# A change to a kernel

A Trainium2 kernel in Tile. Each change is traced through the code before it is run; then its result is given, and at the end why.

## The kernel

This version passes the check below.

~~~python
import math
from collections import defaultdict
from contextlib import ExitStack
import concourse.bass as bass
import concourse.tile as tile
from concourse import mybir
from concourse.bass import ts
from concourse.masks import make_identity
from concourse._compat import with_exitstack
F32 = mybir.dt.float32
AF = mybir.ActivationFunctionType
ALU = mybir.AluOpType
AX = mybir.AxisListType
PSUM = bass.MemoryType.PSUM
DRAM = bass.MemoryType.DRAM
P = 128
W = 512
CW = 1024
@with_exitstack
def tile_graph_attention_then_gcn(
    ctx: ExitStack,
    tc: tile.TileContext,
    x: bass.AP,
    xT: bass.AP,
    adj: bass.AP,
    adjT: bass.AP,
    wqT: bass.AP,
    wkT: bass.AP,
    wvT: bass.AP,
    bq: bass.AP,
    bk: bass.AP,
    bv: bass.AP,
    w1: bass.AP,
    b1: bass.AP,
    w2: bass.AP,
    b2: bass.AP,
    out: bass.AP,
):
    nc = tc.nc
    N, D = x.shape
    H = w1.shape[1]
    NT = N // P
    ND = D // P
    NG = N // W
    NP = NT // 2
    HW = W // 2
    NCK = N // CW
    PER = W // P
    HALF_SCALE = 0.5 / math.sqrt(D)
    EPS = 1e-5
    ctx.enter_context(tc.manual_schedule())
    const = ctx.enter_context(tc.tile_pool(name="const", bufs=1))
    dram = ctx.enter_context(tc.tile_pool(name="dram", bufs=1, space=DRAM))
    psum = ctx.enter_context(tc.tile_pool(name="psum", bufs=2, space=PSUM))
    ident = const.tile([P, P], F32, name="ident")
    ones = const.tile([P, P], F32, name="ones")
    half_t = const.tile([P, 1], F32, name="half_t")
    bq_t = const.tile([P, ND], F32, name="bq_t")
    bk_t = const.tile([P, ND], F32, name="bk_t")
    b1_t = const.tile([P, 2], F32, name="b1_t")
    t_sb = const.tile([P, NT, H], F32, name="t_sb")
    c_sb = const.tile([P, NT], F32, name="c_sb")
    c0_t = const.tile([P, 1], F32, name="c0_t")
    ub_t = const.tile([P, ND], F32, name="ub_t")
    u_d = [dram.tile([P, 7, 2, HW], F32, name=f"u_d{g}") for g in range(NG)]
    s_d = {
        (k, d): dram.tile([P, 2, 2, P], F32, name=f"s_d{k}_{d}")
        for k in range(4)
        for d in range(NG)
    }
    BLOCKS = ((0, 2), (2, 4), (4, 8), (8, 12), (12, 16))
    xs_d = {a: dram.tile([P, 4, b - a, 2 * P], F32, name=f"xs_d{a}") for a, b in BLOCKS}
    x1_d = [dram.tile([P, 2, D], F32, name=f"x1_d{i}") for i in range(NT // 2)]
    utp = ctx.enter_context(tc.tile_pool(name="utp", bufs=8, side="right"))
    att = ctx.enter_context(ExitStack())
    sap = att.enter_context(tc.tile_pool(name="sap", bufs=8, side="right"))
    accp = att.enter_context(tc.tile_pool(name="accp", bufs=1, side="right"))
    bcp = att.enter_context(tc.tile_pool(name="bcp", bufs=1, side="right"))
    small = att.enter_context(tc.tile_pool(name="small", bufs=4, side="right"))
    xnp = att.enter_context(tc.tile_pool(name="xnp", bufs=3, side="right"))
    form = ExitStack()
    mp = form.enter_context(tc.tile_pool(name="mp", bufs=1, side="right"))
    m_t = mp.tile([P, ND, D], F32, name="m_t")
    g_t = mp.tile([P, D], F32, name="g_t")
    xtp = form.enter_context(tc.tile_pool(name="xtp", bufs=2, side="right"))
    uop = form.enter_context(tc.tile_pool(name="uop", bufs=1, side="right"))
    def bank(tag, name, bufs=1):
        return psum.tile([P, W], F32, tag=tag, name=name, bufs=bufs)
    m_tags = ["m0", "m1"]
    def mbank(name):
        m_tags.append(m_tags.pop(0))
        return bank(m_tags[-1], name)
    S1, S2, S3, S4, A11, A12, A22 = range(7)
    B11, B21, B22, T1, T2, T3, T4 = range(7)
    B12 = T4
    OPERANDS = {1: (A11, B11), 2: (A12, B21), 3: (S4, B22), 4: (A22, T4), 5: (S1, T1),
                6: (S2, T2), 7: (S3, T3)}
    ORDER = (1, 2, 6, 7, 5, 4, 3)
    UT, UO, XTS, SA, S, XN, CB, MB, MACC, LACC, O, OT, RL, XR, T = ({} for _ in range(15))
    def load_xts(b):
        XTS[b] = xtp.tile([P, ND, W], F32, tag="xt", name=f"xt{b}")
        nc.sync.dma_start(XTS[b], xT[:, ts(b, W)].rearrange("(c p) i -> p c i", p=P))
    def u_products(b):
        ps = {}
        def one(o, c):
            def go():
                if c == 0:
                    ps[o] = bank("o", f"psu{b}_{o}", 4)
                nc.tensor.matmul(
                    ps[o], m_t[:, c, ts(o, P)], XTS[b][:, c, :], start=c == 0, stop=c == ND - 1
                )
                if c == ND - 1:
                    if o == 0:
                        if b:
                            UO[b] = uop.tile([P, 7, 2, HW], F32, tag="ut", name=f"uo{b}")
                        else:
                            for k in ORDER:
                                new_operand(0, k)
                    pair = (B11, B12) if o < 2 else (B21, B22)
                    if b:
                        to = UO[b][:, pair[0] : pair[1] + 1 : pair[1] - pair[0], o % 2, :]
                        todo = [(to, ps[o].rearrange("p (h i) -> p h i", h=2))]
                    else:
                        todo = [
                            (UT[0, pair[h]][:, o % 2, :], ps[o][:, ts(h, HW)]) for h in range(2)
                        ]
                    for to, src in todo:
                        nc.scalar.activation(
                            to, src, AF.Identity, bias=ub_t[:, o : o + 1], scale=HALF_SCALE
                        )
                    if o == ND - 1:
                        if b:
                            combine_u(nc.gpsimd, {k: UO[b][:, k] for k in range(7)})
                            nc.gpsimd.dma_start(u_d[b], UO[b])
                        else:
                            combine_u(nc.vector, {k: UT[0, k] for k in range(7)})
            return go
        return [one(o, c) for o in range(ND) for c in range(ND)]
    def combine_u(eng, ut):
        for out_, a, b_ in ((T1, B12, B11), (T2, B22, T1), (T3, B22, B12), (T4, B21, T2)):
            eng.tensor_tensor(ut[out_], ut[a], ut[b_], ALU.subtract)
    def new_operand(g, k):
        b = OPERANDS[k][1]
        UT[g, b] = utp.tile([P, 2, HW], F32, tag="ut", name=f"ut{g}_{b}")
        return b
    def load_operand(g, k):
        b = new_operand(g, k)
        nc.sync.dma_start(UT[g, b], u_d[g][:, b])
    PLAIN = {A11: (0, 0), A12: (2, 0), A22: (2, 1)}
    def plain(d, a):
        c, t = PLAIN[a]
        return XTS[d].rearrange("p c (t a j) -> p c t a j", t=2, j=P)[:, c : c + 2, t]
    def form_s(d):
        a11, a12, a22 = (plain(d, a) for a in (A11, A12, A22))
        a21 = XTS[d].rearrange("p c (t a j) -> p c t a j", t=2, j=P)[:, 0:2, 1]
        for a in (A11, A12, A22):
            SA[0, d, a] = plain(d, a)
        for a in (S1, S2, S3, S4):
            SA[0, d, a] = sap.tile([P, 2, 2, P], F32, tag="sa", name=f"sa0_{d}_{a}")
        s1, s2, s3, s4 = (SA[0, d, a] for a in (S1, S2, S3, S4))
        tt = nc.vector.tensor_tensor
        return [
            lambda: tt(s1, a21, a22, ALU.add),
            lambda: tt(s2, s1, a11, ALU.subtract),
            lambda: tt(s3, a11, a21, ALU.subtract),
            lambda: tt(s4, a12, s2, ALU.subtract),
        ]
    def store_s(d):
        for a in (S1, S2, S3, S4):
            nc.sync.dma_start(s_d[a, d], SA[0, d, a])
    def load_s(g, d, k):
        a = OPERANDS[k][0]
        SA[g, d, a] = sap.tile([P, 2, 2, P], F32, tag="sa", name=f"sa{g}_{d}_{a}")
        if a in PLAIN:
            c, t = PLAIN[a]
            src = xT[c * P : (c + 2) * P, d * W + t * 2 * P : d * W + (t + 1) * 2 * P]
            nc.sync.dma_start(
                SA[g, d, a].rearrange("p c a j -> p c (a j)"),
                src.rearrange("(c p) i -> p c i", p=P),
            )
        else:
            nc.sync.dma_start(SA[g, d, a], s_d[a, d])
    def sum_x(q):
        w = t_sb[:, ts(q % 3, 8), :].rearrange("p (a b) c -> p a (b c)", a=4)
        a11, a21, a12, a22 = (w[:, k] for k in range(4))
        nc.sync.dma_start(
            w.rearrange("p (t a) c -> p t (a c)", t=2),
            x[ts(q // 2, W), :].rearrange("(t j p) d -> j p t d", p=P, t=2)[q % 2],
        )
        def row_part(r):
            if q >= PER // 2:
                row_parts(q // 2 * PER + q % 2 + 2 * r, w[:, 2 * r : 2 * r + 2].rearrange("p a d -> p (a d)"))
        def add():
            tt = nc.gpsimd.tensor_tensor
            tt(a22, a21, a22, ALU.add)
            tt(a21, a21, a11, ALU.subtract)
            tt(a11, a22, a11, ALU.subtract)
            tt(a12, a12, a11, ALU.subtract)
        def store():
            a = max(a for a, _ in BLOCKS if a <= q)
            nc.gpsimd.dma_start(xs_d[a][:, :, q - a, :], w)
        T["sum_x", q] = row_part, add, store
    def begin_scores(g, d):
        S[g, d] = adjp.tile([P, 2, 2, W], F32, tag="adj", name=f"s{g}_{d}")
        s = S[g, d].rearrange("p t j i -> p (t j) i")
        nc.scalar.copy(s, CB[g].unsqueeze(1).to_broadcast([P, 4, W]))
    def add_scores(g, d):
        s = S[g, d].rearrange("p t j i -> p (t j) i")
        nc.gpsimd.dma_start(
            s,
            adjT[ts(d, 4 * P), ts(g, W)].rearrange("(t p) i -> p t i", p=P),
            accum_op=ALU.add,
        )
    def pair(g, q):
        return S[g, q // 2][:, :, q % 2]
    def spread(col, name):
        dg = sap.tile([P, PER, P], F32, tag="sa", name=f"diag{name}")
        nc.vector.tensor_tensor(
            dg,
            ident.unsqueeze(1).to_broadcast([P, PER, P]),
            col.unsqueeze(2).to_broadcast([P, PER, P]),
            ALU.mult,
        )
        T["diag", name] = dg
    def in_every_row(name, into):
        dg = T.pop(("diag", name))
        ps = mbank(f"bc{name}")
        nc.tensor.matmul(ps, ones, dg.rearrange("p r i -> p (r i)"), start=True, stop=True)
        nc.scalar.copy(into, ps)
    def load_rows(g):
        XR[g] = rowp.tile([P, PER, D], F32, tag="xr", name=f"xr{g}")
        nc.sync.dma_start(XR[g], x[ts(g, W), :].rearrange("(r p) d -> p r d", p=P))
    def row_parts(i, xr):
        product = t_sb[:, 24 : 24 + PER, :].rearrange("p a b -> p (a b)")
        nc.vector.scalar_tensor_tensor(
            product, xr, 1.0, g_t, ALU.mult, ALU.mult, accum_out=c_sb[:, i : i + 1]
        )
    def add_c0(g):
        c = c_sb[:, ts(g, PER)]
        nc.vector.tensor_scalar(c, c, c0_t, None, ALU.add)
        spread(c, f"c{g}")
    def row_consts(g):
        CB[g] = bcp.tile([P, W], F32, tag="cb", name=f"cb{g}")
        in_every_row(f"c{g}", CB[g])
    def qk(g, d, k, j):
        if k == 1 and j == 0:
            T["X"] = bank("x", f"X{g}_{d}")
        if k in (2, 7) and j == 0:
            T["Y"] = bank("y", f"Y{g}_{d}_{k}")
        a, b = OPERANDS[k]
        for c in range(2):
            nc.tensor.matmul(
                T["X" if k in (1, 6, 5, 3) else "Y"][:, ts(j, HW)],
                SA[g, d, a][:, c, j, :],
                UT[g, b][:, c, :],
                start=k in (1, 2, 7) and j == 0 and c == 0,
                stop=c == 1,
                skip_group_check=True,
            )
    def qk_read(g, d, k):
        ps = T["X" if k in (1, 6, 5, 3) else "Y"].rearrange("p (j i) -> p j i", j=2)
        h, i = {1: (0, 0), 2: (0, 0), 6: (1, 0), 7: (1, 1), 5: (1, 1), 4: (1, 0), 3: (0, 1)}[k]
        ck = S[g, d][:, h, :, ts(i, HW)]
        nc.vector.tensor_tensor(ck, ps, ck, ALU.add)
    def new_max(g, q, h):
        ck = pair(g, q)
        if q == 0:
            if h == 0:
                MACC[g] = accp.tile([P, W], F32, tag="macc", name=f"macc{g}")
                nc.vector.tensor_tensor(MACC[g], ck[:, 0, :], ck[:, 1, :], ALU.max)
        else:
            nc.vector.tensor_tensor(MACC[g], MACC[g], ck[:, h, :], ALU.max)
    def turn(acc, name):
        ps = mbank(name)
        for r in range(PER):
            nc.tensor.transpose(ps[:, ts(r, P)], acc[:, ts(r, P)], ident)
        return ps.rearrange("p (r j) -> p r j", j=P)
    def turn_max(g):
        ps = turn(MACC[g], f"mt{g}")
        m = small.tile([P, PER], F32, tag="m", name=f"m{g}")
        nc.vector.tensor_reduce(m, ps, AX.X, ALU.max)
        spread(m, f"m{g}")
    def spread_max(g):
        MB[g] = bcp.tile([P, W], F32, tag="mb", name=f"mb{g}")
        in_every_row(f"m{g}", MB[g])
    def shift(g, q, h):
        ck = pair(g, q)[:, h, :]
        nc.vector.tensor_tensor(ck, ck, MB[g], ALU.subtract)
    def exps(g, q):
        ck = pair(g, q)
        nc.scalar.activation(ck, ck, AF.Exp, scale=2.0)
    def sums(g, q):
        ck = pair(g, q)
        if q == 0:
            LACC[g] = accp.tile([P, W], F32, tag="lacc", name=f"lacc{g}")
            nc.gpsimd.tensor_tensor(LACC[g], ck[:, 0, :], ck[:, 1, :], ALU.add)
        else:
            for h in range(2):
                nc.gpsimd.tensor_tensor(LACC[g], LACC[g], ck[:, h, :], ALU.add)
    PHASES = [(g, a, b, k) for g in range(NG) for a, b in BLOCKS for k in ORDER]
    def load_x(n):
        g, a, b, k = PHASES[n]
        pool = xnp2 if n % 4 == 3 else xnp
        XN[n] = pool.tile([P, b - a, 2 * P], F32, tag="xn", name=f"xn{n}")
        plain = {1: (0, 0), 2: (1, 0), 4: (1, 1)}
        if k in plain:
            t, f = plain[k]
            src = x.rearrange("(d t j p) f -> t p d j f", p=P, t=2, j=2)[t]
            for d in range(a // 2, b // 2):
                nc.sync.dma_start(
                    XN[n][:, 2 * d - a : 2 * d - a + 2], src[:, d, :, ts(f, 2 * P)]
                )
        else:
            nc.sync.dma_start(XN[n], xs_d[a][:, {6: 0, 7: 1, 3: 2, 5: 3}[k]])
    def quarters(g, q):
        ck = pair(g, q)
        return ck[:, 0, :HW], ck[:, 0, HW:], ck[:, 1, :HW], ck[:, 1, HW:]
    def px_t2(g, q):
        b11, b12, _, b22 = quarters(g, q)
        nc.gpsimd.tensor_tensor(b12, b12, b11, ALU.subtract)
        nc.gpsimd.tensor_tensor(b12, b22, b12, ALU.subtract)
    def px_t34(g, q):
        b = pair(g, q)[:, :, :HW]
        t2 = pair(g, q)[:, 0, HW:].unsqueeze(1).to_broadcast([P, 2, HW])
        nc.vector.tensor_tensor(b, b, t2, ALU.subtract)
    def px_t1(g, q):
        _, t2, _, b22 = quarters(g, q)
        nc.vector.tensor_tensor(t2, b22, t2, ALU.subtract)
    px_reads = []
    def px_read(g, first, k):
        letter = "PX" if k in (1, 6, 5, 3) else "PY"
        ps = T[letter].rearrange("p (f i) -> p f i", f=2)
        f, i = {1: (0, 0), 2: (0, 0), 6: (1, 0), 7: (1, 1), 5: (1, 1), 4: (1, 0), 3: (0, 1)}[k]
        to = OT[g][:, 2 * f : 2 * f + 2, ts(i, HW)]
        def go():
            if first and k in (1, 6, 7, 3):
                nc.scalar.copy(to, ps)
            else:
                nc.vector.tensor_tensor(to, ps, to, ALU.add)
        px_reads.append((letter, go))
    def read_px(letters=("PX", "PY")):
        for one in list(px_reads):
            if one[0] in letters:
                px_reads.remove(one)
                one[1]()
    PX_US = 0.43
    def px_items(g):
        def one(n, q, f):
            _, a, b, k = PHASES[n]
            def go():
                if q == a and f == 0:
                    if n + 3 < len(PHASES):
                        load_x(n + 3)
                    if k in (6, 5, 3, 4):
                        read_px(("PY",) if k == 4 else ("PX",))
                    if k == 1 and a == 0:
                        OT[g] = rowp.tile([P, ND, W], F32, tag="ot", name=f"ot{g}")
                    if k in (1, 2, 7):
                        T["PX" if k == 1 else "PY"] = bank("o", f"p{n}", 4)
                begins = k in (1, 2, 7) and q == a
                nc.tensor.matmul(
                    T["PX" if k in (1, 6, 5, 3) else "PY"][:, ts(f, HW)],
                    XN[n][:, q - a, ts(f, P)],
                    quarters(g, q)[{1: 0, 2: 2, 6: 1, 7: 0, 5: 1, 4: 2, 3: 3}[k]],
                    start=begins and f == 0,
                    stop=q == b - 1,
                    skip_group_check=True,
                )
                if f == 1:
                    if k == 6:
                        px_t34(g, q)
                    if k == 7:
                        px_t1(g, q)
                    if q == b - 1:
                        px_read(g, a == 0, k)
            return PX_US, go
        return [
            one(n, q, f)
            for n, (g_, a, b, k) in enumerate(PHASES)
            if g_ == g
            for q in range(a, b)
            for f in range(2)
        ]
    def row_sums(g):
        ps = turn(LACC[g], f"l{g}")
        l = small.tile([P, PER], F32, tag="l", name=f"l{g}")
        nc.vector.tensor_reduce(l, ps, AX.X, ALU.add)
        RL[g] = small.tile([P, PER], F32, tag="rl", name=f"rl{g}")
        nc.vector.reciprocal(RL[g], l)
    def add_bv(g):
        xr = XR[g]
        for r in range(PER):
            nc.gpsimd.tensor_tensor(xr[:, r, :], xr[:, r, :], bv_t, ALU.add)
    def norm_stats(pool, r):
        stats = pool.tile([P, nc.vector.BN_STATS_DIM], F32, tag="stats", name="stats")
        nc.vector.bn_stats(stats, r)
        mv = pool.tile([P, nc.vector.BN_AGGR_DIM], F32, tag="mv", name="mv")
        nc.vector.bn_aggr(mv, stats)
        rstd = pool.tile([P, 1], F32, tag="rstd", name="rstd")
        nc.gpsimd.tensor_scalar(rstd, mv[:, 1:2], EPS, None, ALU.add)
        nc.gpsimd.tensor_tensor(rstd, rstd, half_t, ALU.pow)
        shift = pool.tile([P, 1], F32, tag="shift", name="shift")
        nc.gpsimd.tensor_scalar(shift, mv[:, 0:1], rstd, -1.0, ALU.mult, ALU.mult)
        return shift, rstd
    def norm_apply(r, shift, rstd):
        nc.scalar.activation(r, r, AF.Identity, bias=shift, scale=rstd)
    def layer_norm(pool, r):
        norm_apply(r, *norm_stats(pool, r))
    def rows_out(g, r, c):
        if c == 0 and r == 0:
            read_px()
        if c == 0:
            T["ro"] = mbank(f"x1_{g}_{r}")
        ps = T["ro"]
        nc.tensor.matmul(
            ps, OT[g][:, c, ts(r, P)], wv_t[:, c, :], start=c == 0, stop=c == ND - 1
        )
        if c == ND - 1:
            xr = XR[g][:, r, :]
            nc.vector.scalar_tensor_tensor(xr, ps, RL[g][:, r : r + 1], xr, ALU.mult, ALU.add)
            T["norm", g, r] = norm_stats(small, xr)
    def rows_norm(g, r):
        norm_apply(XR[g][:, r, :], *T.pop(("norm", g, r)))
    def add_b2(g, r):
        xb = sap.tile([P, D], F32, tag="sa", name=f"xb{g}_{r}")
        nc.gpsimd.tensor_tensor(xb, XR[g][:, r, :], b2_t, ALU.add)
        i = g * PER + r
        nc.gpsimd.dma_start(x1_d[i // 2][:, i % 2], xb)
    def project(g, r):
        ps = mbank(f"x1ps{g}_{r}")
        for c in range(ND):
            nc.tensor.transpose(ps[:, ts(c, P)], XR[g][:, r, ts(c, P)], ident)
        x1t = rowp.tile([P, ND, P], F32, tag="x1t", name=f"x1t{g}_{r}")
        nc.scalar.copy(x1t.rearrange("p c i -> p (c i)"), ps)
        T["x1t", g, r] = x1t
    def project2(g, r):
        x1t = T.pop(("x1t", g, r))
        ps = mbank(f"tps{g}_{r}")
        for c in range(ND):
            nc.tensor.matmul(
                ps[:, :H], x1t[:, c, :], w1_t[:, c, :], start=c == 0, stop=c == ND - 1
            )
        nc.vector.tensor_copy(t_sb[:, g * PER + r, :], ps[:, :H])
    def row_items(g, between):
        def item(us, f, *args):
            return us, lambda: f(*args)
        def out(r):
            return [item(0.86, rows_out, g, r, c) for c in range(ND)]
        def norm(r):
            return [item(0, rows_norm, g, r), item(0, add_b2, g, r)]
        def pro(r):
            return [item(0.44, project, g, r)]
        def pro2(r):
            return [item(0.9, project2, g, r)]
        w = between
        return [
            *out(0), *out(1), *norm(0), *out(2), *norm(1), *out(3), *norm(2), *w(2), *pro(0),
            *norm(3), *w(2), *pro(1), *w(2), *pro2(0), *w(2), *pro(2), *w(2), *pro2(1), *w(2),
            *pro(3), *w(2), *pro2(2), *w(4), *pro2(3),
        ]
    with tc.tile_pool(name="wqk", bufs=1) as wp:
        wk_t = wp.tile([P, ND, D], F32, name="wk_t")
        wq_t = wp.tile([P, ND, D], F32, name="wq_t")
        wk_n = wp.tile([P, ND, D], F32, name="wk_n")
        wq_n = wp.tile([P, ND, D], F32, name="wq_n")
        bq_r = wp.tile([P, W], F32, name="bq_r")
        bk_r = wp.tile([P, W], F32, name="bk_r")
        g_c = wp.tile([P, ND], F32, name="g_c")
        nc.scalar.dma_start(bk_t, bk)
        nc.scalar.dma_start(bq_t, bq)
        for w_t, wT in ((wq_t, wqT), (wk_t, wkT)):
            for o in range(2):
                nc.sync.dma_start(
                    w_t[:, :, ts(o, D // 2)],
                    wT.rearrange("(c p) o -> p c o", p=P)[:, :, ts(o, D // 2)],
                )
        make_identity(nc, ident)
        nc.gpsimd.memset(ones, 1.0)
        nc.gpsimd.memset(half_t, -0.5)
        load_xts(0)
        rows0 = t_sb[:, : PER * PER, :].rearrange("p (r a) b -> p r (a b)", r=PER)
        nc.sync.dma_start(rows0, x[:W, :].rearrange("(r p) d -> p r d", p=P))
        load_xts(1)
        for i in range(4):
            nc.gpsimd.dma_start(
                b1_t[ts(i // 2, H // 2), i % 2 : i % 2 + 1], b1[ts(i % 2, H // 2), :]
            )
        def evict(n, out_, in_):
            if n % 2:
                nc.vector.tensor_copy(out_, in_)
            else:
                nc.scalar.copy(out_, in_)
        def times(w_t, b_r, into):
            product = t_sb[:, 24 : 24 + PER, :].rearrange("p a b -> p (a b)")
            for c in range(into.shape[1]):
                nc.vector.scalar_tensor_tensor(
                    product,
                    w_t[:, c, :],
                    HALF_SCALE,
                    b_r,
                    ALU.mult,
                    ALU.mult,
                    accum_out=into[:, c : c + 1],
                )
        for name, b_t, b_r in (("bk", bk_t, bk_r), ("bq", bq_t, bq_r)):
            spread(b_t, name)
            in_every_row(name, b_r)
        for w_t, w_n in ((wq_t, wq_n), (wk_t, wk_n)):
            for o in range(ND):
                ps = bank("o", f"psw{o}", 4)
                for c in range(ND):
                    nc.tensor.transpose(ps[:, ts(c, P)], w_t[:, c, ts(o, P)], ident)
                evict(o, w_n[:, o, :], ps)
        times(wq_t, bk_r, g_c)
        spread(g_c, "g")
        times(wk_t, bq_r, ub_t)
        for a in range(ND):
            ps = bank("o", f"psm{a}", 4)
            for o in range(ND):
                nc.tensor.matmul(
                    ps, wq_n[:, o, ts(a, P)], wk_n[:, o, :], start=o == 0, stop=o == ND - 1
                )
            evict(a, m_t[:, a, :], ps)
            if a == 1:
                in_every_row("g", g_t)
                times(bq_r.unsqueeze(1), bk_r, c0_t)
                for r in range(PER):
                    row_parts(r, rows0[:, r, :])
                add_c0(0)
    SLOTS = 12
    adjp = ctx.enter_context(tc.tile_pool(name="adjp", bufs=SLOTS))
    first = u_products(0)
    for f in first[:ND]:
        f()
    row_consts(0)
    begin_scores(0, 0)
    add_scores(0, 0)
    for f in form_s(0):
        f()
    for f in first[ND:]:
        f()
    hooks = defaultdict(list)
    def at(unit, n, f, *args):
        n += unit * len(ORDER)
        hooks[n // len(ORDER), n % len(ORDER)].append(lambda: f(*args))
    def run(unit, n):
        for f in hooks.pop((unit, n), ()):
            f()
    work = {}
    work[0] = 11, [(0.86, f) for g in range(1, 6) for f in u_products(g)]
    work[11] = 7, [(0.86, f) for g in range(6, NG) for f in u_products(g)]
    for g in range(2, NG):
        at(max((g - 1) * ND * ND // 7 - 1, 0), 0, load_xts, g)
    formed = {}
    for d in range(NG):
        if d:
            at(2 * d - 2, 4, lambda d: formed.update({d: form_s(d)}), d)
            for n in range(4):
                at(2 * d - 2, 4 + 3 * n, lambda d, n: formed[d][n](), d, n)
        at(2 * d, 1, store_s, d)
    for q in range(NP):
        at(max(q - 1, 0), 0, sum_x, q)
        for r in range(2):
            at(q, 3 + 2 * r, lambda q, r: T["sum_x", q][0](r), q, r)
        at(q, 6, lambda q: T["sum_x", q][1](), q)
        at(q + 1, 2, lambda q: T["sum_x", q][2](), q)
    HH = H // 2
    ST = {}
    def left(src, a, q):
        t, h = {A11: (0, 0), A12: (1, 0), A22: (1, 1)}[a]
        return src[:, 2 * q + t, ts(h, HH)]
    def sums_of(src, into, half, qa, qb):
        if qa == half:
            for a in (S1, S2, S3, S4):
                into[a, half] = utp.tile([P, 2, HW], F32, tag="ut", name=f"st{len(into)}")
        v = src.rearrange("p (q t) (g h) -> p t g q h", t=2, g=2)[:, :, :, qa:qb]
        a11, a21, a12, a22 = (v[:, t, h] for t in range(2) for h in range(2))
        s1, s2, s3, s4 = (
            into[a, half].rearrange("p c (q h) -> p (c q) h", h=HH)[:, qa - half : qb - half]
            for a in (S1, S2, S3, S4)
        )
        tt = nc.gpsimd.tensor_tensor
        tt(s1, a21, a22, ALU.add)
        tt(s2, s1, a11, ALU.subtract)
        tt(s3, a11, a21, ALU.subtract)
        tt(s4, a12, s2, ALU.subtract)
    def sum_t(half, qa, qb):
        sums_of(t_sb, ST, half, qa, qb)
    ORDER1 = (1, 2, 6, 5, 7, 4, 3)
    BANKS = {1: "x", 2: "y", 6: "o", 5: "o", 7: "o", 4: "o", 3: "m0"}
    loads = []
    UNITS = []
    parts = []
    blocks = [(0, 0, 512), (0, 2048, 512), (1, 0, 512), (1, 2048, 256)]
    for n, (_, i0, w) in enumerate(blocks):
        pairs = 512 // w
        for q in range(0, NP, pairs):
            UNITS.append((n, q, pairs))
            for s in range(2):
                if pairs == 1:
                    loads.append((2 * q * P, 2, i0 + s * 2 * w, 2 * w))
                else:
                    loads.append((2 * (q + s) * P, 2, i0, 4 * w))
    i0 = 2048 + 1024
    for cols in (W, W // 2, W // 2):
        parts.append((i0, cols, len(loads)))
        per = 2048 // cols
        loads += [(j * P, per, i0, cols) for j in range(0, NT, per)]
        i0 += cols
    assert i0 == N
    CK, TT, BK = {}, {}, {}
    def load_to(u):
        while len(CK) < min(2 * u + 2, len(loads)):
            j, tiles, i, cols = loads[len(CK)]
            ck = adjp.tile([P, tiles, cols], F32, tag="adj", name=f"ck{len(CK)}")
            nc.sync.dma_start(
                ck, adjT[j : j + tiles * P, i : i + cols].rearrange("(t p) i -> p t i", p=P)
            )
            CK[len(CK)] = ck
    def right(u, i, half, b):
        pairs = UNITS[u][2]
        w = 512 // pairs
        m, s = (2 * u + half, 0) if pairs == 1 else (2 * u + i, half)
        if b in (T1, T3, T2):
            return TT[m][:, (T1, T3, T2).index(b), ts(s, w)]
        t, h = {B11: (0, 0), T4: (0, 1), B21: (1, 0), B22: (1, 1)}[b]
        return CK[m].rearrange("p t (s h w) -> p t s h w", h=2, w=w)[:, t, s, h]
    def b_side(u):
        def views(m):
            w = 512 // UNITS[u][2]
            v = CK[m].rearrange("p t (s h w) -> p t h s w", h=2, w=w)
            return v, TT[m].rearrange("p k (s w) -> p k s w", w=w)
        def t13(m):
            TT[m] = adjp.tile([P, 3, W], F32, tag="adj", name=f"tt{m}")
            v, t = views(m)
            nc.vector.tensor_tensor(t[:, :2], v[:, :, 1], v[:, 0], ALU.subtract)
        def t2(m):
            v, t = views(m)
            nc.vector.tensor_tensor(t[:, 2], v[:, 1, 1], t[:, 0], ALU.subtract)
        def t4(m):
            v, t = views(m)
            nc.vector.tensor_tensor(v[:, 0, 1], v[:, 1, 0], t[:, 2], ALU.subtract)
        return [lambda f=f, m=m: f(m) for f in (t13, t2, t4) for m in (2 * u, 2 * u + 1)]
    def open_block(n):
        w = blocks[n][2]
        BK[n] = {
            k: bank(BANKS[k], f"b{n}_{k}", 4 if BANKS[k] == "o" else 1)[:, :w] for k in (1, 2)
        }
    def product(u, k):
        n, q0, pairs = UNITS[u]
        if k not in BK[n]:
            w = blocks[n][2]
            BK[n][k] = bank(BANKS[k], f"b{n}_{k}", 4 if BANKS[k] == "o" else 1)[:, :w]
        src, sums = (h_sb, SH) if blocks[n][0] else (t_sb, ST)
        a, b = OPERANDS[k]
        for i in range(pairs):
            q = q0 + i
            if a in (A11, A12, A22):
                lhs = left(src, a, q)
            else:
                lhs = sums[a, q // 8 * 8].rearrange("p c (q h) -> p (c q) h", h=HH)[:, q % 8]
            for half in range(2):
                nc.tensor.matmul(
                    BK[n][k][ts(half, HH)],
                    lhs,
                    right(u, i, half, b),
                    start=q == 0,
                    stop=q == NP - 1,
                )
    def strassen(n, beside, done=()):
        w = blocks[n][2]
        mine = [u for u, (b, _, _) in enumerate(UNITS) if b == n]
        if n not in BK:
            open_block(n)
        def post(k):
            add = lambda to, a: nc.vector.tensor_tensor(to, BK[n][k], a, ALU.add)
            if k == 1:
                C[n] = [
                    pools[1].tile([P, 2 * w], F32, tag=c, name=f"{c}{n}", padded_shape=[P, 2 * W])
                    for c in ("cl", "ch")
                ]
            c11, c12, c21, c22 = (c[:, ts(i, w)] for c in C[n] for i in range(2))
            if k == 1:
                nc.scalar.copy(c21, BK[n][k])
            elif k == 2:
                add(c11, c21)
            elif k == 6:
                add(c21, c21)
            elif k == 5:
                add(c12, c21)
            elif k == 7:
                add(c22, c12)
                add(c21, c21)
            elif k == 4:
                add(c21, c21)
            else:
                add(c12, c12)
        for u in mine:
            load_to(u + 2)
            ahead = b_side(u + 1) if u + 1 < len(UNITS) else []
            for s, k in enumerate(ORDER1):
                if s < len(ahead):
                    ahead[s]()
                for f in beside.pop(7 * (u - mine[0]) + s, ()):
                    f()
                if (u, k) not in done:
                    product(u, k)
                if u == mine[-1]:
                    post(k)
        assert not beside
    C, SH, pools = {}, {}, []
    spare = [(u, k) for u in range(3) for k in (1, 2)]
    EARLY, MID, LATE = (1, 2, 4), (2, 4, 6), (3, 5, 6)
    PREP = [
        (1, LATE), (2, EARLY), (2, LATE), (3, MID), (4, EARLY), (4, LATE), (5, EARLY), (5, LATE),
        (6, MID), (7, MID), (8, EARLY), (8, LATE), (9, MID), (10, MID), (11, MID), (12, MID),
    ]
    for n in range(NG * NG * len(ORDER)):
        (g, d), k = divmod(n // len(ORDER), NG), ORDER[n % len(ORDER)]
        if g:
            unit, place = divmod(2 * (n - 5), len(ORDER))
            at(unit, place, load_s, g, d, k)
    for g in range(NG):
        s0 = g * NP
        s1 = s0 + NP
        if g:
            for n, k in enumerate(ORDER):
                at(s0 - 2 + (2 * n + 1) // 7, (2 * n + 1) % 7, load_operand, g, k)
            at(s0 - 2, 1, add_c0, g)
            at(s0 - 2, 3, row_consts, g)
        for q in range(NP):
            d, j = divmod(q, 2)
            if (g or d) and j == 0:
                at(s0 + q - 2, 4, begin_scores, g, d)
                at(s0 + q - 2, 5, add_scores, g, d)
            for h in range(2):
                n = 1 + 3 * (2 * j + h) if d < NP // 2 - 1 else 2 * j + h
                at(s0 + 2 * d + 2 + n // 7, n % 7, new_max, g, q, h)
            unit, (n0, n1, n2) = PREP[q]
            at(s1 + unit, n0, shift, g, q, 0)
            at(s1 + unit, n1, shift, g, q, 1)
            at(s1 + unit, n1, exps, g, q)
            at(s1 + unit, n2, sums, g, q)
            at(s1 + unit, n2, px_t2, g, q)
        at(s1, 5, turn_max, g)
        at(s1 + 1, 1, spread_max, g)
        if g < NG - 1:
            at(s1 + 13, 4, row_sums, g)
        at(s1 + 14, 0, load_rows, g)
        at(s1 + 15, 0, add_bv, g)
        px = px_items(g)
        if g == NG - 1:
            for n, (u, k) in enumerate(spare):
                px.insert((8, 14, 20, 26, 90, 150)[n], (0.86, lambda u=u, k=k: product(u, k)))
        if g:
            px.reverse()
            by = 3 if g == NG - 1 else 1
            items = row_items(g - 1, lambda n: [px.pop() for _ in range(n * by)])
            work[s1 + 1] = NP, items + px[::-1]
        else:
            work[s1 + 3] = NP - 2, px
    at(NP + 2, 3, load_x, 0)
    at(NP + 2, 4, load_x, 1)
    at(NP + 2, 5, load_x, 2)
    last_unit = (NG + 1) * NP + 1
    at(last_unit - 5, 0, lambda: [sum_t(0, 0, 8), sum_t(8, 8, 14)])
    at(NG * NP + 1, 0, load_to, 1)
    at(NG * NP + 7, 0, load_to, 2)
    for s_, f in enumerate(b_side(0)):
        at(last_unit - 4, 2 * s_, f)
    at(NG * NP + 1, 0, open_block, 0)
    todo, per_gap, owed = [], 0.0, 0.0
    for unit in range(last_unit):
        if unit == NP + 2:
            form.close()
            wvp = att.enter_context(tc.tile_pool(name="wvp", bufs=1, side="right"))
            bv_t = wvp.tile([P, D], F32, name="bv_t")
            b2_t = wvp.tile([P, D], F32, name="b2_t")
            wv_t = wvp.tile([P, ND, D], F32, name="wv_t")
            w1_t = wvp.tile([P, ND, H], F32, name="w1_t")
            rowp = att.enter_context(tc.tile_pool(name="rows", bufs=1, side="right"))
            xnp2 = att.enter_context(tc.tile_pool(name="xnp2", bufs=1, side="right"))
        if unit == NP + 6:
            nc.sync.dma_start(wv_t, wvT.rearrange("(c p) o -> p c o", p=P))
            nc.sync.dma_start(w1_t, w1.rearrange("(c p) h -> p c h", p=P))
            nc.sync.dma_start(bv_t, bv.to_broadcast([P, D]))
            nc.sync.dma_start(b2_t, b2.to_broadcast([P, D]))
        if unit in work:
            assert not todo
            units, todo = work.pop(unit)
            per_gap, owed = sum(us for us, _ in todo) / (units * len(ORDER)), 0.0
        for n in range(len(ORDER)):
            run(unit, n)
            g, place = divmod(unit * len(ORDER) + n, NP * len(ORDER))
            d, place = divmod(place, 2 * len(ORDER))
            k, j = ORDER[place // 2], place % 2
            ready = len(px_reads)
            if g < NG:
                qk(g, d, k, j)
                if j == 1:
                    qk_read(g, d, k)
            for _ in range(ready):
                px_reads.pop(0)[1]()
            owed += per_gap
            while todo and owed > 0.2:
                us, f = todo.pop(0)
                owed -= us
                f()
    assert not todo and not work
    assert not hooks
    g = NG - 1
    beside = defaultdict(list)
    def put(n, f, *args):
        beside[n].append(lambda: f(*args))
    m_tags[:] = ["m1"]
    put(3, read_px)
    put(3, row_sums, g)
    for r in range(PER):
        for c in range(ND):
            put(9 + 6 * r, rows_out, g, r, c)
        put(14 + 6 * r, rows_norm, g, r)
        put(14 + 6 * r, add_b2, g, r)
        put(35 + 6 * r, project, g, r)
        put(38 + 6 * r, project2, g, r)
    put(60, sum_t, 8, 14, 16)
    def last_pools():
        att.close()
        return [
            ctx.enter_context(tc.tile_pool(name=name, bufs=bufs, side="right"))
            for name, bufs in (("hp", 1), ("cp", 1), ("yp", 4), ("rows1", 6), ("small1", 4))
        ]
    put(61, lambda: pools.extend(last_pools()))
    strassen(0, beside, spare)
    hp, _, yp, rowp, small = pools
    h_sb = hp.tile([P, NT, H], F32, name="h_sb")
    w2_t = hp.tile([H, D], F32, name="w2_t")
    nc.gpsimd.dma_start(w2_t, w2)
    def relu(cs):
        for h, c in enumerate(cs):
            nc.scalar.activation(c, c, AF.Relu, bias=b1_t[:, h : h + 1])
    def h_rows(n, c, h, g):
        ps = mbank(f"hps{n}_{h}_{g}")
        for k in range(4):
            nc.tensor.transpose(ps[:, ts(k, P)], c[:, ts(4 * g + k, P)], ident)
        to = h_sb[:, ts(n, NT // 2), :].rearrange("p (s r) c -> p s r c", s=2)
        nc.scalar.copy(
            to[:, :, ts(g, 4), ts(h, HH)], ps.rearrange("p (r s c) -> p s r c", s=2, c=HH)
        )
    def beside_h(n, c, late):
        put(0, relu, c)
        for i in range(4):
            put(8 + 3 * i, h_rows, n, c[i // 2], i // 2, i % 2)
        put(late, sums_of, h_sb, SH, 8 * n, 8 * n, 8 * n + 8)
    beside_h(0, C[0], 58)
    strassen(1, beside)
    beside_h(1, C[1], 19)
    strassen(2, beside)
    XP, pending = {}, []
    def load_pair(i):
        if i < NT // 2:
            XP[i] = rowp.tile([P, 2, D], F32, tag="x1", name=f"xp{i}")
            nc.gpsimd.dma_start(XP[i], x1_d[i])
    def out_row(uT, i):
        if i % 2 == 0:
            load_pair(i // 2 + 4)
        ps = mbank(f"ops{i}")
        nc.tensor.matmul(ps, uT, w2_t, start=True, stop=True)
        y = XP[i // 2][:, i % 2]
        nc.vector.tensor_tensor(y, ps, y, ALU.add)
        layer_norm(small, y)
        nc.scalar.dma_start(out[ts(i, P), :], y)
    def rows_of(n, cs):
        _, i0, w = blocks[n]
        for s in range(2):
            y = yp.tile([P, 2 * w], F32, tag="y", name=f"y{n}_{s}", padded_shape=[P, 1024])
            for h, c in enumerate(cs):
                nc.scalar.dma_start(y[ts(h, HH)], c[ts(s, HH)])
            for r in range(2 * w // P):
                pending.append((y[:, ts(r, P)], i0 // P + s * (2 * w // P) + r))
    def some_rows(n):
        for _ in range(min(n, len(pending))):
            out_row(*pending.pop(0))
    put(0, rows_of, 2, C[2])
    for i in range(4):
        put(1, load_pair, i)
    for n in range(18, 54, 6):
        put(n, some_rows, 1)
    strassen(3, beside)
    m_tags[:] = ["m0", "m1"]
    for n, (i0, cols, ld) in enumerate(parts):
        acc = bank("o", f"acce{n}", 4)[:, :cols]
        per = 2048 // cols
        for j in range(NT):
            if j % (2 * per) == 0:
                load_to((ld + j // per) // 2 + 5)
            if n == 0 and j == 0:
                rows_of(3, C[3])
            if j % (2, 5, 10)[n] == (1, 3, 4)[n]:
                some_rows(1)
            nc.tensor.matmul(
                acc,
                h_sb[:, j, :],
                CK[ld + j // per][:, j % per, :],
                start=j == 0,
                stop=j == NT - 1,
            )
        uT = yp.tile([P, cols], F32, tag="y", name=f"uTe{n}", padded_shape=[P, 1024])
        nc.vector.tensor_copy(uT, acc)
        pending += [(uT[:, ts(r, P)], i0 // P + r) for r in range(cols // P)]
    some_rows(len(pending))
def kernel(**inputs):
    import numpy as np
    import concourse.bacc as bacc
    from concourse.bass_utils import run_bass_kernel_spmd
    a = {n: np.asarray(v) for n, v in inputs.items()}
    x, adj = a["x"], a["adj"]
    def columns(b):
        return b.reshape(-1, P).T
    laid_out = {
        "x": x,
        "xT": x.T,
        "adj": adj,
        "adjT": adj.T,
        "wqT": a["L0_gnn_Wq"].T,
        "wkT": a["L0_gnn_Wk"].T,
        "wvT": a["L0_gnn_Wv"].T,
        "bq": columns(a["L0_gnn_bq"]),
        "bk": columns(a["L0_gnn_bk"]),
        "bv": a["L0_gnn_bv"].reshape(1, -1),
        "w1": a["L1_gnn_W1"],
        "b1": a["L1_gnn_b1"].reshape(-1, 1),
        "w2": a["L1_gnn_W2"],
        "b2": a["L1_gnn_b2"].reshape(1, -1),
    }
    nc = bacc.Bacc("TRN2", target_bir_lowering=False, num_devices=1)
    arrays, args = {}, {}
    for name, v in laid_out.items():
        v = np.ascontiguousarray(v)
        arrays[f"in_{name}_dram"] = v
        args[name] = nc.dram_tensor(
            f"in_{name}_dram", v.shape, mybir.dt.from_np(v.dtype), kind="ExternalInput"
        ).ap()
    args["out"] = nc.dram_tensor("out_0_dram", x.shape, F32, kind="ExternalOutput").ap()
    with tile.TileContext(nc) as tc:
        tile_graph_attention_then_gcn(tc, **args)
    r = run_bass_kernel_spmd(nc, [arrays], core_ids=[0])
    return r.results[0]["out_0_dram"]
~~~

## The check

Each version is built for the chip and then run in the instruction-level simulator with its race detector on. The run must end, and the outputs must be finite and agree with the reference within bounds. A version can fail by a data race, a semaphore race, a deadlock, NaN or inf, wrong values, a read of memory that it has not written, or a refusal by the build. The simulator fills memory that was never written with NaN and refuses most reads of bytes that still belong to an earlier tile. Tile gives a tile its slot at its first write; tiles of one tag take their slots in the order in which the code first writes them, while other ready work may be reordered; a deadlock over slots is found when the kernel is built. The race detector takes semaphore waits and drains, with what follows from them, as order. Queue order serves between TensorE's matmuls and transposes, except in the row-tile case below; on another engine it does not order a compute instruction's write after an earlier compute instruction's read, whatever the distance. It also counts as data races, when nothing orders them, two engines on one PSUM bank and 32-partition quadrant, reads included; two matmuls from different row tiles of one tiling mode into one bank and quadrant; and two Pool instructions in which different Q7 cores both read or both write the same 16 partitions, the cores being counted from each operand's start partition. A wait on an engine's compute instruction covers its earlier compute instructions. Most reads of SBUF or PSUM bytes last written under another tensor's name are refused, padding included.

## Change 1, to the kernel above

~~~diff
--- before.py
+++ after.py
@@ -53,7 +53,7 @@
     dram = ctx.enter_context(tc.tile_pool(name="dram", bufs=1, space=DRAM))
     psum = ctx.enter_context(tc.tile_pool(name="psum", bufs=2, space=PSUM))
     ident = const.tile([P, P], F32, name="ident")
-    ones = const.tile([P, P], F32, name="ones")
+    ones = const.tile([P, 1], F32, name="ones")
     half_t = const.tile([P, 1], F32, name="half_t")
     bq_t = const.tile([P, ND], F32, name="bq_t")
     bk_t = const.tile([P, ND], F32, name="bk_t")
@@ -96,6 +96,9 @@
     OPERANDS = {1: (A11, B11), 2: (A12, B21), 3: (S4, B22), 4: (A22, T4), 5: (S1, T1),
                 6: (S2, T2), 7: (S3, T3)}
     ORDER = (1, 2, 6, 7, 5, 4, 3)
+    FAST_V = range(NG - 2)
+    QUARTER = {1: (0, 0), 2: (0, 0), 6: (1, 0), 7: (1, 1), 5: (1, 1), 4: (1, 0), 3: (0, 1)}
+    L = {}
     UT, UO, XTS, SA, S, XN, CB, MB, MACC, LACC, O, OT, RL, XR, T = ({} for _ in range(15))
     def load_xts(b):
         XTS[b] = xtp.tile([P, ND, W], F32, tag="xt", name=f"xt{b}")
@@ -225,7 +228,9 @@
     def in_every_row(name, into):
         dg = T.pop(("diag", name))
         ps = mbank(f"bc{name}")
-        nc.tensor.matmul(ps, ones, dg.rearrange("p r i -> p (r i)"), start=True, stop=True)
+        nc.tensor.matmul(
+            ps, ones.to_broadcast([P, P]), dg.rearrange("p r i -> p (r i)"), start=True, stop=True
+        )
         nc.scalar.copy(into, ps)
     def load_rows(g):
         XR[g] = rowp.tile([P, PER, D], F32, tag="xr", name=f"xr{g}")
@@ -386,18 +391,26 @@
         l = small.tile([P, PER], F32, tag="l", name=f"l{g}")
         nc.vector.tensor_reduce(l, ps, AX.X, ALU.add)
         RL[g] = small.tile([P, PER], F32, tag="rl", name=f"rl{g}")
-        nc.vector.reciprocal(RL[g], l)
+        if g in FAST_V:
+            L[g] = l
+            nc.vector.scalar_tensor_tensor(RL[g], l, EPS, l, ALU.mult, ALU.mult)
+        else:
+            nc.vector.reciprocal(RL[g], l)
     def add_bv(g):
         xr = XR[g]
         for r in range(PER):
             nc.gpsimd.tensor_tensor(xr[:, r, :], xr[:, r, :], bv_t, ALU.add)
-    def norm_stats(pool, r):
+            if g in FAST_V:
+                nc.scalar.activation(
+                    xr[:, r, :], xr[:, r, :], AF.Copy, scale=L[g][:, r : r + 1]
+                )
+    def norm_stats(pool, r, eps=EPS):
         stats = pool.tile([P, nc.vector.BN_STATS_DIM], F32, tag="stats", name="stats")
         nc.vector.bn_stats(stats, r)
         mv = pool.tile([P, nc.vector.BN_AGGR_DIM], F32, tag="mv", name="mv")
         nc.vector.bn_aggr(mv, stats)
         rstd = pool.tile([P, 1], F32, tag="rstd", name="rstd")
-        nc.gpsimd.tensor_scalar(rstd, mv[:, 1:2], EPS, None, ALU.add)
+        nc.gpsimd.tensor_scalar(rstd, mv[:, 1:2], eps, None, ALU.add)
         nc.gpsimd.tensor_tensor(rstd, rstd, half_t, ALU.pow)
         shift = pool.tile([P, 1], F32, tag="shift", name="shift")
         nc.gpsimd.tensor_scalar(shift, mv[:, 0:1], rstd, -1.0, ALU.mult, ALU.mult)
@@ -419,6 +432,48 @@
             xr = XR[g][:, r, :]
             nc.vector.scalar_tensor_tensor(xr, ps, RL[g][:, r : r + 1], xr, ALU.mult, ALU.add)
             T["norm", g, r] = norm_stats(small, xr)
+    def rows_out_fast(g, k, j):
+        ot = OT[g].rearrange("p (f c) (h i) -> p f h c i", f=2, h=2)
+        a11, a12, a21, a22 = (ot[:, f, h] for h in range(2) for f in range(2))
+        tt = nc.vector.tensor_tensor
+        def read(k):
+            ps = T["VX" if k in (1, 6, 5, 3) else "VY"].rearrange("p (j o) -> p j o", j=2)
+            h, i = QUARTER[k]
+            to = XR[g][:, 2 * h : 2 * h + 2, ts(i, HW)]
+            tt(to, ps, to, ALU.add)
+        def stats(*rs):
+            for r in rs:
+                T["norm", g, r] = norm_stats(small, XR[g][:, r, :], RL[g][:, r : r + 1])
+        if (k, j) == (1, 0):
+            read_px()
+            T["s3"] = rowp.tile([P, 2, HW], F32, tag="x1t", name=f"s3_{g}")
+            tt(T["s3"], a11, a21, ALU.subtract)
+            tt(a21, a21, a22, ALU.add)
+        if j == 0 and k in (1, 2, 7):
+            T["VX" if k == 1 else "VY"] = mbank(f"v{g}_{k}")
+        lhs = {1: a11, 2: a12, 6: a11, 7: T["s3"], 5: a21, 4: a22, 3: a12}[k]
+        for c in range(2):
+            nc.tensor.matmul(
+                T["VX" if k in (1, 6, 5, 3) else "VY"][:, ts(j, HW)],
+                lhs[:, c, ts(j, P)],
+                WV[OPERANDS[k][1]][:, c, :],
+                start=k in (1, 2, 7) and j == 0 and c == 0,
+                stop=c == 1,
+                skip_group_check=True,
+            )
+        n = ORDER.index(k)
+        if j == 0 and n:
+            read(ORDER[n - 1])
+            if k == 2:
+                tt(a11, a21, a11, ALU.subtract)
+            if k == 6:
+                tt(a12, a12, a11, ALU.subtract)
+            if k == 3:
+                stats(2, 3)
+        if (k, j) == (3, 1):
+            T["last", g] = lambda: (read(3), stats(0, 1))
+    def rows_last(g):
+        T.pop(("last", g))()
     def rows_norm(g, r):
         norm_apply(XR[g][:, r, :], *T.pop(("norm", g, r)))
     def add_b2(g, r):
@@ -453,6 +508,13 @@
         def pro2(r):
             return [item(0.9, project2, g, r)]
         w = between
+        if g in FAST_V:
+            return [
+                *(item(0.86, rows_out_fast, g, k, j) for k in ORDER for j in range(2)),
+                *w(1), item(0, rows_last, g), *norm(2), *norm(3), *w(2), *pro(2), *norm(0), *w(2),
+                *pro(3), *norm(1), *w(2), *pro2(2), *w(2), *pro(0), *w(2), *pro2(3), *w(2),
+                *pro(1), *w(2), *pro2(0), *w(4), *pro2(1),
+            ]
         return [
             *out(0), *out(1), *norm(0), *out(2), *norm(1), *out(3), *norm(2), *w(2), *pro(0),
             *norm(3), *w(2), *pro(1), *w(2), *pro2(0), *w(2), *pro(2), *w(2), *pro2(1), *w(2),
@@ -778,6 +840,10 @@
             b2_t = wvp.tile([P, D], F32, name="b2_t")
             wv_t = wvp.tile([P, ND, D], F32, name="wv_t")
             w1_t = wvp.tile([P, ND, H], F32, name="w1_t")
+            wvs_t = wvp.tile([P, 3, 2, HW], F32, name="wvs_t")
+            v = wv_t.rearrange("p (f c) (h o) -> p f h c o", f=2, h=2)
+            WV = {B11: v[:, 0, 0], T3: v[:, 0, 1], B21: v[:, 1, 0], B22: v[:, 1, 1]}
+            WV.update({b: wvs_t[:, n] for n, b in enumerate((T1, T2, T4))})
             rowp = att.enter_context(tc.tile_pool(name="rows", bufs=1, side="right"))
             xnp2 = att.enter_context(tc.tile_pool(name="xnp2", bufs=1, side="right"))
         if unit == NP + 6:
@@ -785,6 +851,14 @@
             nc.sync.dma_start(w1_t, w1.rearrange("(c p) h -> p c h", p=P))
             nc.sync.dma_start(bv_t, bv.to_broadcast([P, D]))
             nc.sync.dma_start(b2_t, b2.to_broadcast([P, D]))
+        if unit == NP + 10:
+            b12 = WV[T3]
+            for to, a, b_ in (
+                (T1, b12, B11), (T2, WV[B22], T1), (T3, WV[B22], None), (T4, WV[B21], T2)
+            ):
+                nc.gpsimd.tensor_tensor(WV[to], a, b12 if b_ is None else WV[b_], ALU.subtract)
+        if unit == max(FAST_V) * NP + 2 * NP + 14:
+            nc.sync.dma_start(WV[T3], wvT[: 2 * P, HW:].rearrange("(c p) o -> p c o", p=P))
         if unit in work:
             assert not todo
             units, todo = work.pop(unit)
~~~

### Trace

1. Hunks, in order.
   - `ones` shrinks from [P, P] to [P, 1].
   - `FAST_V`, `QUARTER` and `L` are new names.
   - `in_every_row` uses `ones.to_broadcast([P, P])` as the stationary operand.
   - `row_sums` makes `RL` = l·EPS·l for fast g and keeps `L[g]`.
   - `add_bv` adds a ScalarE scale by `L`; `norm_stats` takes `eps`.
   - `rows_out_fast` and `rows_last` are new: banks from `mbank` (tags m0, m1), tile `s3` in tag `x1t`, in-place changes to `OT[g]`.
   - `row_items` has a new list for fast g.
   - `wvs_t` and the `WV` views are new; the T operands are formed at unit NP+10; one quarter of `wv_t` is reloaded late.

2. Sizes. `BLOCKS` ends at 16 pairs, so NP=16, NT=32, N=4096, NG=8. The [P, W] banks fit D=512 with ND=4, and H=128. `FAST_V` is 0..5.

3. Is there space for `wvs_t`? Per-partition bytes, with 32-byte padding:
   - const: 512 + 16384 + 128 + seven small tiles at 32 = 17248.
   - adjp 12·8192 = 98304; utp 16384; sap 16384; accp 4096; bcp 4096; xnp 12288; small 7·4·32 = 896.
   - These sum to 169696.
   - After `form.close()`: wvp 2048+2048+8192+2048+6144 = 20480, rows 8192+8192+2048 = 18432, xnp2 4096, together 43008.
   - The total is 212704 against about 212,800. It fits by about 100 bytes, and the smaller `ones` is what makes room.

4. Is the broadcast `ones` legal? It keeps dim 0 over 128 partitions and has a zero step along the free dim. The Trainium skill's SBUF page takes partitions from dim 0 and treats later dims as element steps, so nothing moves between partitions. `memset(ones, 1.0)` writes the one column that is read.

5. Is the scaled norm right? The row becomes l·(x+bv) + unnormalised product, which is l times the old row. Layer norm of that with EPS·l² equals the old result. `L[g]` is written at s1+13 and read in `add_bv` at s1+15; tag `l` has 4 slots. The values hold.

6. Is the Strassen algebra right?
   - a21 becomes S1, s3 = a11−a21 is taken first, a11 becomes S2 after k=2, and a12 becomes S4 after k=6.
   - The right operands are formed as in `combine_u`.
   - X sums products 1, 6, 5, 3; Y holds 2, and a second Y holds 7 then 4.
   - Reads go to c11 (1, 2), c21 (6, 4), c22 (7, 5) and c12 (3), with `QUARTER` as in `qk_read`.
   - Each start is on j=0, c=0. It clears the bank's bits, and j=1 then overwrites its clear columns.
   - Each `read` is issued before the next product enters its bank.

7. `WV[T3]` overwrites b12 in place at unit 26, after the loads of unit 22 and after T1 has read b12. The reload is at unit 5·16+32+14 = 126. The fast rows of g=5 run from unit 113, and the plain rows of g=6 from unit 129. The reload sits between them.

8. Which banks do VX and VY get? `m_tags.append(m_tags.pop(0))` followed by `m_tags[-1]` alternates m0 and m1 strictly on every call, and `bank(tag, name, bufs=1)` gives each tag one slot. `rows_out_fast` calls `mbank` at k=1 (VX), k=2 (VY) and k=7 (a new VY). VX stays live from k=1 until `read(3)` in `rows_last`.

9. Run by hand for g=1, which carries row items of g=0.
   - Work starts at unit s1+1 = 33. Items cost 14·0.86 + 4·0.44 + 4·0.9 = 17.40, and px 224·0.43 = 96.32, so per_gap = 113.72/112 = 1.015.
   - n=0: item (1,0) runs and `v0_1` takes tag A. owed falls to 0.155, so the loop stops.
   - n=1: `run` comes first. The hook `at(s1 + 1, 1, spread_max, g)` calls `in_every_row`, so `bcm1` takes tag B. owed rises to 1.171; (1,1) leaves 0.311, and (2,0) follows.
   - In (2,0), `mbank("v0_2")` takes tag A again, the slot of `v0_1`.

10. Could `v0_1` be released before `v0_2` is first written? Its accessors include the matmuls of k=6, 5 and 3 and `read(3)`, all written later. The release depends on every accessor, so the first matmul of k=2 waits for the matmuls of k=3.

11. Could reordering get out of it by running 6, 5 and 3 before 2? Product 3 uses a12 as S4, written by `tt(a12, a12, a11, ALU.subtract)`. That overwrites a12, which the k=2 matmuls read as `lhs` (`2: a12`), so the write must follow k=2. The chain is: k=2 needs the slot of `v0_1`; that slot needs k=3; k=3 needs S4; S4 needs k=2. The cycle is in the data as well as in the TensorE order.

12. Does the result hang on where the `spread_max` hook falls? Without a call in between, v_1 is A, v_2 is B and v_7 is A, while VX still awaits k=5 and k=3, which are written after k=7. With the call between v_2 and v_7, `bcm` itself lands on A under a live VX. Each placement gives the slot of VX to another tile before VX ends. The count in step 9 only decides which tile meets it.

13. Remaining places. `s3` shares tag `x1t` with `project` tiles that end before or start after it. `stats(2, 3)` comes after reads 6, 4, 7 and 5; `stats(0, 1)` comes after read 3. The late lookup of `T["VX"]` in `rows_last` still finds the same bank. No second fault appears.

14. Weighing. Space fits narrowly, and the algebra, scaling and operand writes hold. The PSUM slot cycle on tag m0 or m1 is certain on every order and is found while the kernel is built, before any value exists. The forecast is a deadlock over slots at the first fast row group.

Verdict before the run: it deadlocks (chance of passing: 4 in 100).

### Result

The version deadlocked.

~~~text
DeadlockException: Deadlock detected!
Tile sa2_1_6_2341 (needed by I-2342, InstDMACopy from kernel.py::180) is waiting for a slot of tag 'sa' of pool 'sap' (bufs=8); all of that tag's slots are held by sa2_0_0_2195, sa2_0_3_2227, sa2_0_6_2209, sa2_1_0_2319, sa2_1_1_2285, sa2_1_2_2305, sa2_1_4_2243, sa2_1_5_2268.
Tile v0_2_2295 (needed by I-2296, InstMatmult from kernel.py::456) is waiting for a slot of tag 'm0' of pool 'psum' (bufs=1); all of that tag's slots are held by v0_1_2282.
If the tiles on a line above must be live at the same time, raise bufs= for their tag or give some of them another tag.
  line 1018, in kernel: with tile.TileContext(nc) as tc:
~~~

## Trying a fix

Steps 8 to 11 found this: `v0_2_2295`, first written by I-2296 at line 456, waits for `m0`, held by `v0_1_2282`. The line-180 wait of `sa2_1_6_2341`, with eight `sa` tiles held, follows from stalled TensorE. VX needs a slot outside `mbank`'s rotation.

~~~diff
--- before.py
+++ after.py
@@ -451,5 +451,6 @@
             tt(a21, a21, a22, ALU.add)
         if j == 0 and k in (1, 2, 7):
-            T["VX" if k == 1 else "VY"] = mbank(f"v{g}_{k}")
+            name = f"v{g}_{k}"
+            T["VX" if k == 1 else "VY"] = bank("o", name, 4) if k == 1 else mbank(name)
         lhs = {1: a11, 2: a12, 6: a11, 7: T["s3"], 5: a21, 4: a22, 3: a12}[k]
         for c in range(2):
~~~

At (1, 0) the last reads of the `o` banks have been issued, so VX finds one of four, and only one px product opens another before `rows_last`. Each VY ends before `m0` and `m1` come round again, even with `spread_max` between. PSUM stays at eight banks. The remaining risk is a hidden fault: the narrow SBUF margin, the single `x1t` slot, or the ScalarE scaling in `add_bv`. The traced order makes a pass likely. Chance of passing: 85 in 100.

The patched version passed the check.

The pass confirms that VX in an `o` slot removes the slot cycle, and with it the `sa` wait. It does not test on its own the choice to leave VY on `mbank`, and the patched version was not run on a chip. The patch cures the fault and keeps the whole fast path. It gives up one of the four `o` slots to VX until `rows_last`, which leaves three for the px products meanwhile.

## Why change 1 failed

Tiles of one tag share its slots, and a slot frees only after every accessor of its tile, late ones included. The message shows it at work: `v0_2` waits for the one `m0` slot, which `v0_1` still holds. VX has readers written after the next tiles of its tag, and the S4 operand of product 3 closes the cycle in the data. Before the change, `rows_out` used one bank at a time and finished it before its own next `mbank` call.

On a chip. The build stops while the instructions are being ordered, so no program exists and nothing reaches a chip.

The trace in hindsight. The forecast was right, by the real cause. Steps 9 to 11 decided it. Recounted: 12.04 + 1.76 + 3.60 = 17.40, plus 224·0.43 = 96.32, gives 113.72/112 = 1.015; owed goes 0.155, 1.171, 0.311, so (2, 0) runs in the second place, as traced. The space sum, 212704 against about 212,800, also recounts, as do units 26, 113, 126 and 129.

Step 6 is false in "a11 becomes S2 after k=2" and "a12 becomes S4 after k=6": both `tt` calls stand under `j == 0`, so they precede the j=1 matmuls of k=2 and k=6. Nothing turns on it, since those matmuls do not read the operand being changed. Steps 2 and 3 infer D=512 and H=128, since the input shapes are not printed. The patched version's pass settles for the check the doubts over space, algebra and the broadcast `ones`.

To carry over. When a change holds one bank of a rotation of single-slot tags across several further allocations, list every call that advances the rotation while it is held, hooks of other work included. Where one returns to the held tag before the held tile's last accessor, check that no remaining accessor depends on the new tile, through data or queue order.
